# A change to a kernel

A Trainium2 kernel in raw Bass. Each change is traced through the code before it is run; then its result is given, and at the end why.

## The inputs

From the reference program:

~~~python
kernel_name = 'mk_seq_postln_d1_jaxref_r4_21fde0'
_drawn_inputs = setup_inputs
def setup_inputs(seed: int=0):
    np.random.seed(seed)
    _w = jnp.asarray
    def _L0_attn_setup():
        import jax, jax.numpy as jnp
        import numpy as np
        D_MODEL = 512
        NUM_HEADS = 16
        HEAD_DIM = D_MODEL // NUM_HEADS
        def _rotary(x, head_dim):
            T = x.shape[-2]
            pos = jnp.arange(T, dtype=jnp.float32)[:, None]
            dim = jnp.arange(head_dim // 2, dtype=jnp.float32)[None, :]
            angle = pos * (1.0 / jnp.power(10000.0, 2.0 * dim / head_dim))
            cos = jnp.cos(angle)
            sin = jnp.sin(angle)
            x1 = x[..., :head_dim // 2]
            x2 = x[..., head_dim // 2:]
            return jnp.concatenate([x1 * cos - x2 * sin, x2 * cos + x1 * sin], axis=-1)
        key = jax.random.key(seed)
        ks = jax.random.split(key, 9)
        B, T, D, H, HD = (2, 512, D_MODEL, NUM_HEADS, HEAD_DIM)
        s = 1.0 / np.sqrt(D)
        return {'x': jax.random.normal(ks[0], (B, T, D), jnp.float32), 'Wq': jax.random.normal(ks[1], (D, D), jnp.float32) * s, 'bq': jnp.zeros((D,), jnp.float32), 'Wk': jax.random.normal(ks[2], (D, HD), jnp.float32) * s, 'bk': jnp.zeros((HD,), jnp.float32), 'Wv': jax.random.normal(ks[3], (D, HD), jnp.float32) * s, 'bv': jnp.zeros((HD,), jnp.float32), 'Wo': jax.random.normal(ks[4], (D, D), jnp.float32) * s, 'bo': jnp.zeros((D,), jnp.float32)}
    _L0_attn_in = _L0_attn_setup()
    def _L0_ffn_setup():
        import jax, jax.numpy as jnp
        import numpy as np
        EPS = 1e-08
        def _quantize(w):
            gamma = jnp.mean(jnp.abs(w))
            return jnp.clip(jnp.round(w / (gamma + EPS)), -1.0, 1.0)
        def _bitlinear(x, w):
            return jnp.matmul(x, _quantize(w).T)
        key = jax.random.key(seed)
        k1, k2, k3, k4 = jax.random.split(key, 4)
        d, h = (512, 1408)
        x = jax.random.normal(k1, (4, 512, d), dtype=jnp.float32)
        w1 = jax.random.normal(k2, (h, d), dtype=jnp.float32)
        w2 = jax.random.normal(k3, (h, d), dtype=jnp.float32)
        w3 = jax.random.normal(k4, (d, h), dtype=jnp.float32)
        return {'x': x, 'w1': w1, 'w2': w2, 'w3': w3}
    _L0_ffn_in = _L0_ffn_setup()
    _d = {'L0_attn_x': _L0_attn_in['x'], 'L0_attn_Wq': _L0_attn_in['Wq'], 'L0_attn_bq': _L0_attn_in['bq'], 'L0_attn_Wk': _L0_attn_in['Wk'], 'L0_attn_bk': _L0_attn_in['bk'], 'L0_attn_Wv': _L0_attn_in['Wv'], 'L0_attn_bv': _L0_attn_in['bv'], 'L0_attn_Wo': _L0_attn_in['Wo'], 'L0_attn_bo': _L0_attn_in['bo'], 'L0_ffn_w1': _L0_ffn_in['w1'], 'L0_ffn_w2': _L0_ffn_in['w2'], 'L0_ffn_w3': _L0_ffn_in['w3']}
    _x0 = _d['L0_attn_x']
    _d['L0_attn_x'] = jax.random.normal(jax.random.fold_in(jax.random.key(seed), 1), (4, 512, 512), dtype=_x0.dtype)
    del _x0
    return _d
def setup_inputs(seed=0):
    import zlib
    import numpy as np
    out = dict(_drawn_inputs(seed))
    spreads = {'L0_attn_bq': (0.0, 0.553),
     'L0_attn_bk': (0.0, 0.764),
     'L0_attn_bv': (0.0, 0.1),
     'L0_attn_bo': (0.0, 0.1)}
    factors = {}
    for name, (base, spread) in spreads.items():
        noise = np.random.default_rng([zlib.crc32(name.encode()), seed]).standard_normal(out[name].shape)
        drawn = base * np.exp(spread * noise) if base else spread * noise
        out[name] = jnp.asarray(drawn.astype(out[name].dtype))
    for name, factor in factors.items():
        out[name] = (out[name] * factor).astype(out[name].dtype)
    return out
~~~

## The kernel

This version passes the check below. Parts that the changes do not touch are left out, as marked.

~~~python
from contextlib import ExitStack
import numpy as np
import concourse.bass as bass
from concourse import mybir
F32 = mybir.dt.float32
F32R = mybir.dt.float32r
F16 = mybir.dt.float16
ALU = mybir.AluOpType
ACT = mybir.ActivationFunctionType
AX = mybir.AxisListType
RADD = bass.bass_isa.ReduceOp.add
P = 128
B, T, D, H, F = 4, 512, 512, 16, 1408
HD = D // H
DT = D // P
TT = T // P
HG = H * HD // P
HPG = H // HG
FT = F // P
SCALE = float(HD) ** -0.5
LN_EPS = 1e-5
Q_EPS = 1e-8
H_SCALE = 32.0
G_SCALE = 2 * H_SCALE
PTR = HPG
QR = 2
PIECES = 4
SR = 3
UNITS = ["q0", "k", "q1", "q2", "q3"]
BESIDE = (["up0", "up1", "up2", "up3", "q2", "up4", "up5", "up6", "q3"]
          + [f"up{f}" for f in range(7, FT)] + ["", "dn0", "dn1"])
BESIDE += [""] * (H + 1 - len(BESIDE))
ABS_AT = [0, 2, 10]
QUANTISE_AT = list(range(1, 9)) + list(range(11, 15))
def bank_uses(bank):
    uses = ["q0", "q1", "ht0", "ht2"] if bank == "a" else ["k", "vp", "ht1", "vf", "ht3"]
    for h in range(H + 1):
        if h % HPG == 1 and h > HPG and bank == "a":
            uses.append(f"r{h // HPG - 1}")
        use = BESIDE[h]
        if use[:2] == "up" or (use[:1] == "q" and bank == "a"):
            uses.append(use)
        elif use[:2] == "dn" and (int(use[2:]) % 2 == 0) == (bank == "a"):
            uses.append(use)
    uses += ["dn2", f"r{HG - 1}", "wo0", "wo2"] if bank == "a" else ["dn3", "wo1", "wo3"]
    return uses
def at_use(bank, period, use):
    uses = bank_uses(bank)
    early = [u for u in uses if u[:2] not in ("ht", "up", "dn")]
    if isinstance(period, int) and period == 0:
        return early.index(use) + 1
    if isinstance(period, int) and period == B:
        late = [u for u in uses if u[:2] in ("ht", "up", "dn")]
        return len(early) + (B - 1) * len(uses) + late.index(use) + 1
    return len(early) + (period - 1) * len(uses) + uses.index(use) + 1
def layer(nc, xT, x, wq, small, wo, b_rows, w1, w2, w3, table, out):
    with ExitStack() as ctx:
        def sb(name, shape, dt=F32):
            return ctx.enter_context(nc.sbuf_tensor(name, shape, dt))
        def sem(name):
            return ctx.enter_context(nc.semaphore(name))
# ... lines 62 to 65 left out
        q1 = sb("q1", [P, DT * F], F16)
        q2 = sb("q2", [P, DT * F], F16)
        q3 = sb("q3", [P, FT * D], F16)
# ... lines 69 to 86 left out
        rT = sb("rT", [P, T])
        cx = sb("cx", [P, HG, T])
        stat = sb("stat", [P, 2, TT, 6])
        mv = sb("mv", [P, 2, TT, 2])
        rstd = sb("rstd", [P, 2, TT])
        nhalf = sb("nhalf", [P, 1])
        asum = sb("asum", [P, 3])
        atot = sb("atot", [P, 3])
        thr = sb("thr", [P, 3, 2])
        gT = late[:, 0:FT * T].bitcast(F16).rearrange("p (s f t) -> p s f t", s=2, f=FT)
        hT = late[:, FT * T:FT * T + DT * T].bitcast(F16).rearrange("p (s k t) -> p s k t", s=2, k=DT)
        h_sb = late[:, FT * T + DT * T:FT * T + 2 * DT * T].rearrange("p (t d) -> p t d", t=TT)
        xb = late[:, FT * T + 2 * DT * T:FT * T + 3 * DT * T].rearrange("p (t d) -> p t d", t=TT)
        wk_ld = small_sb[:, 0:DT * HD].rearrange("p (k d) -> p k d", k=DT)
# ... lines 101 to 106 left out
        stage = [late[:, n * DT * F:(n + 1) * DT * F] for n in (0, 1, 0)]
# ... lines 108 to 110 left out
        def bank(name):
            return ctx.enter_context(nc.psum_tensor(name, [P, 512], F32))
# ... lines 113 to 122 left out
        w_ffn = [sem(f"w_ffn{n}") for n in range(3)]
        abs_summed = sem("abs_summed")
        abs_total = sem("abs_total")
        thr_step = sem("thr_step")
        compared = sem("compared")
# ... lines 128 to 142 left out
        hi_done = sem("hi_done")
        lo_done = sem("lo_done")
# ... lines 145 to 168 left out
        def stand(engine):
            engine.sem_inc(stood, 1)
        def ain(b, use):
            return at_use("a", b, use)
        def bin_(b, use):
            return at_use("b", b, use)
        def wide(n):
            return (a_ps, a_filled, a_drained, ain) if n % 2 == 0 else (b_ps, b_filled, b_drained, bin_)
        def gated_tile(b, f):
            return raw[:, f % 2, :] if isinstance(b, int) else b_ps[:, :]
        def piece(ap, c):
            return ap[:, c * DT * F // PIECES:(c + 1) * DT * F // PIECES]
        block = ctx.enter_context(nc.Block())
        @block.sync
        def _(sp):
            sp.dma_start(wq_sb[:, :, :], wq.rearrange("(k p) n -> p k n", p=P)).then_inc(wq_in, 16)
            def stack(b, g):
                sp.wait_ge(lo_done, b * len(UNITS) + UNITS.index(f"q{g}") + 1)
                for j in range(HPG):
                    for r in range(4):
                        half = (hi, lo)[r % 2]
                        sp.dma_start(q_st[HD * r:HD * (r + 1), g % QR * HPG + j, :].bitcast(F32),
                                     half[HD * j:HD * (j + 1), :].bitcast(F32)).then_inc(q_in[j], 16)
            def period(b):
                first = isinstance(b, int)
                sp.dma_start(xT_sb[:, :, :].rearrange("p k t -> p (k t)"), xT[b, :, :]).then_inc(xT_in, 16)
                if first:
                    sp.wait_ge(xT_in, 16)
                    sp.dma_start(stage[0], w1).then_inc(w_ffn[0], 16)
                    sp.dma_start(wo_sb[:, :, :], wo.rearrange("(k p) n -> p k n", p=P)).then_inc(wo_in, 16)
                    sp.dma_start(stage[1], w2).then_inc(w_ffn[1], 16)
                stack(b, 0)
                stack(b, 1)
                if not first:
                    sp.wait_ge(normed, (b * 2 - 1) * TT)
                    stand(sp)
                    sp.dma_start(xb, x[b, :, :].rearrange("(t p) d -> p t d", p=P)).then_inc(x_in, 16)
                sp.wait_ge(scored, (b * H + HPG) * TT)
                stand(sp)
                stack(b, 2)
                if first:
                    sp.wait_ge(quantised, PIECES)
                    sp.dma_start(stage[2], w3).then_inc(w_ffn[2], 16)
                sp.wait_ge(scored, (b * H + 2 * HPG) * TT)
                stand(sp)
                stack(b, 3)
                if first:
                    sp.wait_ge(quantised, 2 * PIECES)
                    sp.dma_start(xb, x[b, :, :].rearrange("(t p) d -> p t d", p=P)).then_inc(x_in, 16)
                sp.wait_ge(a_filled, ain(b, "q3"))
                stand(sp)
            period(0)
            with sp.Fori(1, B) as b:
                period(b)
        @block.gpsimd
        def _(pool):
            pool.memset(nhalf[:, :], -0.5).then_inc(nhalf_set, 1)
            pool.wait_ge(nhalf_set, 1)
            def cosines(b, name):
                u = UNITS.index(name)
                if name == "k":
                    pool.wait_ge(b_drained, bin_(b, "k"))
                else:
                    pool.wait_ge(a_drained, ain(b, name))
                pool.wait_ge(rotated, b * len(UNITS) + u)
                pool.tensor_tensor(rot[:, 0, :], raw[:, u % 2, :], cos_sb, ALU.mult).then_inc(cos_done, 1)
            def total(n):
                pool.wait_ge(abs_summed, n + 1)
                pool.partition_all_reduce(atot[:, n:n + 1], asum[:, n:n + 1], P, RADD).then_inc(abs_total, 1)
            def rstds(c, ln):
                for t in range(TT):
                    n = (c * 2 + ln) * TT + t
                    pool.wait_ge(mv_done, n + 1)
                    stand(pool)
                    pool.tensor_scalar(rstd[:, ln, t:t + 1], mv[:, ln, t, 1:2], LN_EPS, None,
                                       ALU.add).then_inc(eps_added, 1)
                    pool.wait_ge(eps_added, n + 1)
                    pool.tensor_tensor(rstd[:, ln, t:t + 1], rstd[:, ln, t:t + 1], nhalf[:, :],
                                       ALU.pow).then_inc(rstd_done, 1)
            def store(c):
                for t in range(TT):
                    pool.wait_ge(normed, (c * 2 + 1) * TT + t + 1)
                    stand(pool)
                    pool.dma_start(out[c, t * P:(t + 1) * P, :], h_sb[:, t, :]).then_inc(stored, 16)
            def period(b):
                first = isinstance(b, int)
                cosines(b, "q0")
                cosines(b, "k")
                cosines(b, "q1")
                if first:
                    total(0)
                    total(1)
                cosines(b, "q2")
                cosines(b, "q3")
                if first:
                    total(2)
                pool.wait_ge(x_in, (b + 1) * 16)
                for t in range(TT):
                    pool.tensor_tensor(xb[:, t, :], xb[:, t, :], bo_sb, ALU.add).then_inc(bo_added, 1)
                if not first:
                    rstds(b - 1, 1)
                    store(b - 1)
                rstds(b, 0)
            pool.wait_ge(table_in, 16)
            pool.wait_ge(b_in, 16)
            period(0)
            with pool.Fori(1, B) as b:
                period(b)
            rstds(B - 1, 1)
            store(B - 1)
            pool.wait_ge(stored, B * TT * 16)
        @block.scalar
        def _(act):
            act.dma_start(small_sb[:, :], small).then_inc(small_in, 16)
            act.dma_start(table_sb[:, :], table).then_inc(table_in, 16)
            act.dma_start(b_sb[:, :], b_rows.partition_broadcast(P)).then_inc(b_in, 16)
            def unit(b, name):
                u = UNITS.index(name)
                seen = b * len(UNITS) + max(u - 1, 0)
                act.wait_ge(cos_done, seen)
                act.wait_ge(swapped, seen)
                if name == "k":
                    act.wait_ge(b_filled, bin_(b, name))
                    act.activation(raw[:, u % 2, :], b_ps[:, :], ACT.Identity,
                                   bias=bias[:, HG:HG + 1]).then_inc(b_drained, 1)
                else:
                    g = int(name[1:])
                    act.wait_ge(a_filled, ain(b, name))
                    act.activation(raw[:, u % 2, :], a_ps[:, :], ACT.Identity, bias=bias[:, g:g + 1],
                                   scale=-SCALE).then_inc(a_drained, 1)
            def h_high(b, t):
                ps, filled, drained, at = wide(t)
                act.wait_ge(filled, at(b, f"ht{t}"))
                act.activation(hT[:, 0, :, t * P:(t + 1) * P], ps[:, :].rearrange("p (k t) -> p k t", k=DT),
                               ACT.Copy, scale=H_SCALE).then_inc(h_hi, 1)
            def tanh(b, f):
                act.wait_ge(a_filled, ain(b, f"up{f}"))
                if f and isinstance(b, int):
                    act.wait_ge(b_drained, bin_(b, f"up{f - 1}"))
                elif f:
                    act.wait_ge(gated, (b - 1) * FT + f)
                act.activation(th[:, :], a_ps[:, :], ACT.Tanh, scale=0.5 / H_SCALE).then_inc(a_drained, 1)
            def g_high(b, f):
                if isinstance(b, int):
                    act.wait_ge(b_drained, bin_(b, f"up{f}"))
                else:
                    act.wait_ge(gated, (b - 1) * FT + f + 1)
                act.activation(gT[:, 0, f, :], gated_tile(b, f), ACT.Copy).then_inc(g_hi, 1)
            def exps(b, h, t):
                n = h * TT + t
                act.wait_ge(maxed, b * H * TT + n + 1)
                if t == 0:
                    act.wait_ge(transposed, b * H * TT + max(h - 1, 0) * TT)
                act.activation(p_sb[:, h % 2, t, :], s_ps[n % SR][:, :], ACT.Exp,
                               bias=sh_sb[:, n % (2 * SR):n % (2 * SR) + 1], scale=-1.0,
                               accum_out=sums[:, h, t:t + 1]).then_inc(expd, 1)
            def move(b, h, k):
                act.wait_ge(transposed, b * H * TT + h * TT + k + 1)
                if h >= PTR:
                    act.wait_ge(ctx_filled, b * HG + (h - PTR) // HPG + 1)
                act.activation(pt_sb[:, h % PTR, k, :], t_ps[k % 2][:, :], ACT.Copy).then_inc(pt_act, 1)
            def norm_row(b, g):
                act.wait_ge(a_filled, ain(b, f"r{g}"))
                act.wait_ge(ctx_done, b * HG + g)
                act.activation(rT[:, :], a_ps[:, :], ACT.Copy).then_inc(a_drained, 1)
            def period(b):
                first = isinstance(b, int)
                unit(b, "q0")
                unit(b, "k")
                act.wait_ge(b_filled, bin_(b, "vp"))
                act.activation(vp_sb, b_ps[:, :], ACT.Copy).then_inc(b_drained, 1)
                unit(b, "q1")
                if not first:
                    for t in range(TT):
                        h_high(b, t)
                owed = ""
                for h in range(H + 1):
                    use = BESIDE[h]
                    if first and use[:1] != "q":
                        use = ""
                    if owed:
                        g_high(b, int(owed[2:]))
                    if h < H:
                        exps(b, h, 0)
                        exps(b, h, 1)
                    owed = use if use[:2] == "up" else ""
                    if h % HPG == 1 and h > HPG:
                        norm_row(b, h // HPG - 1)
                    if h < H:
                        exps(b, h, 2)
                    if use[:2] == "up":
                        tanh(b, int(use[2:]))
                    if use[:1] == "q":
                        unit(b, use)
                    if h >= 1:
                        move(b, h - 1, 0)
                    if h < H:
                        exps(b, h, 3)
                    if h >= 1:
                        move(b, h - 1, 2)
                    if first and h in ABS_AT:
                        n = ABS_AT.index(h)
                        act.wait_ge(w_ffn[n], 16)
                        act.activation((q1, q2, q3)[n][:, :], stage[n], ACT.Abs,
                                       accum_out=asum[:, n:n + 1]).then_inc(abs_summed, 1)
                norm_row(b, HG - 1)
            act.wait_ge(bias_scaled, 1)
            period(0)
            with act.Fori(1, B) as b:
                period(b)
            for t in range(TT):
# ... lines 380 to 383 left out
        @block.vector
        def _(dve):
            dve.wait_ge(small_in, 16)
            dve.tensor_scalar(bias[:, 0:HG], bias[:, 0:HG], -SCALE, None, ALU.mult).then_inc(bias_scaled, 1)
            dve.tensor_copy(wk_sb[:, :, :, :], wk_ld.unsqueeze(2).broadcast_to([P, DT, HPG, HD])
                            ).then_inc(wk_repeated, 1)
            def thresholds(n):
                dve.wait_ge(abs_total, n + 1)
                dve.tensor_scalar(thr[:, n, 0:1], atot[:, n:n + 1], 1.0 / (D * F), Q_EPS, ALU.mult,
                                  ALU.add).then_inc(thr_step, 1)
                dve.wait_ge(thr_step, 3 * n + 1)
                dve.tensor_scalar(thr[:, n, 1:2], thr[:, n, 0:1], -0.5, None, ALU.mult).then_inc(thr_step, 1)
                dve.wait_ge(thr_step, 3 * n + 2)
                dve.tensor_scalar(thr[:, n, 0:1], thr[:, n, 0:1], 0.5, None, ALU.mult).then_inc(thr_step, 1)
                dve.wait_ge(thr_step, 3 * n + 3)
            def quantise(n, c):
                q, w = piece((q1, q2, q3)[n], c), piece(stage[n], c)
                dve.tensor_scalar(q, w, thr[:, n, 1:2], None, ALU.is_lt).then_inc(compared, 1)
                dve.wait_ge(compared, n * PIECES + c + 1)
                dve.scalar_tensor_tensor(out=q, in0=w, scalar=thr[:, n, 0:1], in1=q, op0=ALU.is_gt,
                                         op1=ALU.subtract).then_inc(quantised, 1)
            def unit(b, name):
                u = UNITS.index(name)
                n = b * len(UNITS) + u
                if name == "k":
                    dve.wait_ge(b_drained, bin_(b, "k"))
                else:
                    dve.wait_ge(a_drained, ain(b, name))
                dve.wait_ge(lo_done, n)
                stand(dve)
                dve.stream_shuffle(rot[:, 1, :], raw[:, u % 2, :],
                                   [(i + HD // 2) % HD for i in range(HD)]).then_inc(swapped, 1)
                dve.wait_ge(swapped, n + 1)
                dve.tensor_tensor(rot[:, 1, :], rot[:, 1, :], sin_sb, ALU.mult).then_inc(sin_done, 1)
                dve.wait_ge(sin_done, n + 1)
                dve.wait_ge(cos_done, n + 1)
                dve.tensor_tensor(rot[:, 1, :], rot[:, 0, :], rot[:, 1, :], ALU.add).then_inc(rotated, 1)
                dve.wait_ge(rotated, n + 1)
                if name == "k":
                    dve.tensor_copy(k_st[0:64, :], rot[0:64, 1, :]).then_inc(k_ready, 1)
                    dve.tensor_copy(k_st[64:128, :], rot[64:128, 1, :]).then_inc(hi_done, 1)
                    dve.wait_ge(hi_done, n + 1)
                    dve.tensor_tensor(k_st[64:128, :], rot[64:128, 1, :], k_st[64:128, :].bitcast(F32),
                                      ALU.subtract).then_inc(lo_done, 1)
                else:
                    g = int(name[1:])
                    for j in range(HPG):
                        dve.wait_ge(q_in[j], (b * HG + g) * 16 * 4)
                    dve.tensor_copy(hi[:, :], rot[:, 1, :]).then_inc(hi_done, 1)
                    dve.wait_ge(hi_done, n + 1)
                    dve.tensor_tensor(lo[:, :], rot[:, 1, :], hi[:, :].bitcast(F32),
                                      ALU.subtract).then_inc(lo_done, 1)
            def h_low(b, t):
                ps, filled, drained, at = wide(t)
                dve.wait_ge(h_hi, (b - 1) * TT + t + 1)
                dve.scalar_tensor_tensor(out=hT[:, 1, :, t * P:(t + 1) * P],
                                         in0=ps[:, :].rearrange("p (k t) -> p k t", k=DT), scalar=H_SCALE,
                                         in1=hT[:, 0, :, t * P:(t + 1) * P], op0=ALU.mult,
                                         op1=ALU.subtract).then_inc(drained, 1)
            def gate(b, f):
                dve.wait_ge(b_filled, bin_(b, f"up{f}"))
                dve.wait_ge(a_drained, ain(b, f"up{f}"))
                if isinstance(b, int):
                    if f >= 2:
                        dve.wait_ge(g_low_done, f - 1)
                    dve.scalar_tensor_tensor(out=raw[:, f % 2, :], in0=th[:, :], scalar=1.0, in1=b_ps[:, :],
                                             op0=ALU.add, op1=ALU.mult).then_inc(b_drained, 1)
                else:
                    dve.scalar_tensor_tensor(out=b_ps[:, :], in0=th[:, :], scalar=1.0, in1=b_ps[:, :],
                                             op0=ALU.add, op1=ALU.mult).then_inc(gated, 1)
            def g_low(b, f):
                dve.wait_ge(g_hi, (b - 1) * FT + f + 1)
                dve.tensor_tensor(gT[:, 1, f, :], gated_tile(b, f), gT[:, 0, f, :], ALU.subtract
                                  ).then_inc(g_low_done if isinstance(b, int) else b_drained, 1)
            def stats(c, ln, t, src):
                n = (c * 2 + ln) * TT + t
                dve.bn_stats(stat[:, ln, t, :], src[:, t, :]).then_inc(stat_done, 1)
                dve.wait_ge(stat_done, n + 1)
                stand(dve)
                dve.bn_aggr(mv[:, ln, t, :], stat[:, ln, t, :]).then_inc(mv_done, 1)
            def norm(c, ln, t, src):
                dve.wait_ge(rstd_done, (c * 2 + ln) * TT + t + 1)
                dve.tensor_scalar(h_sb[:, t, :], src[:, t, :], mv[:, ln, t, 0:1], rstd[:, ln, t:t + 1],
                                  ALU.subtract, ALU.mult).then_inc(normed, 1)
            def ffn_out(b, t):
                ps, filled, drained, at = wide(t)
                dve.wait_ge(filled, at(b, f"dn{t}"))
                dve.scalar_tensor_tensor(out=h_sb[:, t, :], in0=ps[:, :], scalar=1.0 / G_SCALE, in1=h_sb[:, t, :],
                                         op0=ALU.mult, op1=ALU.add).then_inc(drained, 1)
                dve.wait_ge(drained, at(b, f"dn{t}"))
                stats(b - 1, 1, t, h_sb)
            def row_max(b, h, t):
                n = h * TT + t
                dve.wait_ge(scored, b * H * TT + n + 1)
                dve.tensor_reduce(sh_sb[:, n % (2 * SR):n % (2 * SR) + 1], s_ps[n % SR][:, :], AX.X,
                                  ALU.min).then_inc(maxed, 1)
            def move(b, h, k):
                dve.wait_ge(transposed, b * H * TT + h * TT + k + 1)
                if h >= PTR:
                    dve.wait_ge(ctx_filled, b * HG + (h - PTR) // HPG + 1)
                dve.tensor_copy(pt_sb[:, h % PTR, k, :], t_ps[k % 2][:, :]).then_inc(pt_dve, 1)
            def reciprocals(b, g):
                dve.wait_ge(expd, b * H * TT + (g + 1) * HPG * TT)
                hs = slice(g * HPG, (g + 1) * HPG)
                dve.wait_ge(rexp_done, b * HG + g)
                dve.reciprocal(rc[:, hs, :], sums[:, hs, :]).then_inc(recip_done, 1)
                dve.wait_ge(recip_done, b * HG + g + 1)
                dve.tensor_copy(rexp[:, :, :, :], rc[:, hs, :].rearrange("p j t -> p t j").unsqueeze(3)
                                .broadcast_to([P, TT, HPG, HD])).then_inc(rexp_done, 1)
            def normalise(b, g):
                dve.wait_ge(ctx_filled, b * HG + g + 1)
                dve.wait_ge(a_drained, ain(b, f"r{g}"))
                dve.tensor_tensor(cx[:, g, :], c_ps[:, :], rT[:, :], ALU.mult).then_inc(ctx_done, 1)
            def period(b):
                first = isinstance(b, int)
                if first:
                    dve.wait_ge(table_in, 16)
                unit(b, "q0")
                unit(b, "k")
                if first:
                    dve.wait_ge(b_in, 16)
                else:
                    h_low(b, 0)
                    h_low(b, 1)
                dve.wait_ge(b_filled, bin_(b, "vf"))
                dve.tensor_tensor(v_sb[:, :, :], b_ps[:, 0:TT * HD].rearrange("p (t d) -> p t d", t=TT),
                                  bv_sb.unsqueeze(1).broadcast_to([P, TT, HD]), ALU.add
                                  ).then_inc(b_drained, 1)
                if not first:
                    h_low(b, 2)
                    h_low(b, 3)
                unit(b, "q1")
                owed = ""
                for h in range(H + 1):
                    use = BESIDE[h]
                    if first and use[:1] != "q":
                        use = ""
                    if h < H:
                        row_max(b, h, 0)
                    if owed:
                        g_low(b, int(owed[2:]))
                    if h < H:
                        row_max(b, h, 1)
                        row_max(b, h, 2)
                    if h % HPG == 0 and h:
                        reciprocals(b, h // HPG - 1)
                    owed = use if use[:2] == "up" else ""
                    if h >= 1:
                        move(b, h - 1, 1)
                    if h % HPG == 1 and h > HPG:
                        normalise(b, h // HPG - 1)
                    if h < H:
                        row_max(b, h, 3)
                    if use[:2] == "up":
                        gate(b, int(use[2:]))
                    if h >= 1:
                        move(b, h - 1, 3)
                    if use[:1] == "q":
                        unit(b, use)
                    if use[:2] == "dn":
                        ffn_out(b, int(use[2:]))
                    if first and h in QUANTISE_AT:
                        n, c = divmod(QUANTISE_AT.index(h), PIECES)
                        if c == 0:
                            thresholds(n)
                        quantise(n, c)
                if not first:
                    norm(b - 1, 1, 0, h_sb)
                    norm(b - 1, 1, 1, h_sb)
                    ffn_out(b, 2)
                normalise(b, HG - 1)
                if not first:
                    ffn_out(b, 3)
                    norm(b - 1, 1, 2, h_sb)
                    norm(b - 1, 1, 3, h_sb)
                dve.wait_ge(normed, b * 2 * TT)
                for t in range(TT):
                    ps, filled, drained, at = wide(t)
                    dve.wait_ge(bo_added, b * TT + t + 1)
                    dve.wait_ge(filled, at(b, f"wo{t}"))
                    dve.tensor_tensor(xb[:, t, :], ps[:, :], xb[:, t, :], ALU.add).then_inc(drained, 1)
                    dve.wait_ge(drained, at(b, f"wo{t}"))
                    stats(b, 0, t, xb)
                    if t == 1:
# ... lines 568 to 585 left out
        def _(pe):
            pe.wait_ge(wq_in, 16)
            def project_q(b, g):
                pe.wait_ge(a_drained, ain(b, f"q{g}") - 1)
                for k in range(DT):
                    mm = pe.matmul(a_ps[:, :], wq_sb[:, k, g * P:(g + 1) * P], xT_sb[:, k, :],
                                   start=(k == 0), stop=(k == DT - 1))
                mm.then_inc(a_filled, 1)
            def turn_h(b, t):
                ps, filled, drained, at = wide(t)
                pe.wait_ge(normed, (b - 1) * 2 * TT + t + 1)
                pe.wait_ge(drained, at(b, f"ht{t}") - 1)
                for k in range(DT):
                    mm = pe.transpose(ps[:, k * P:(k + 1) * P], h_sb[:, t, k * P:(k + 1) * P], id_sb)
                mm.then_inc(filled, 1)
            def up(b, f, half):
                ps, filled, drained, at = wide(half)
                w = (q1v, q2v)[half]
                if f == 0 and half == 0:
                    pe.wait_ge(b_drained, bin_(b, "ht3"))
                pe.wait_ge(drained, at(b, f"up{f}") - 1)
                for k in range(DT):
                    for s in range(2):
                        mm = pe.matmul(ps[:, :], w[:, k, f * P:(f + 1) * P], hT[:, s, k, :],
                                       start=(k == 0 and s == 0), stop=(k == DT - 1 and s == 1))
                mm.then_inc(filled, 1)
            def down(b, t):
                ps, filled, drained, at = wide(t)
                pe.wait_ge(drained, at(b, f"dn{t}") - 1)
                for f in range(FT):
                    if t == 0 and isinstance(b, int):
                        pe.wait_ge(g_low_done, f + 1)
                    elif t == 0:
                        pe.wait_ge(b_drained, bin_(b, f"up{f}"))
                    for s in range(2):
                        mm = pe.matmul(ps[:, :], gT[:, s, f, t * P:(t + 1) * P], q3v[:, f, :],
                                       start=(f == 0 and s == 0), stop=(f == FT - 1 and s == 1))
                mm.then_inc(filled, 1)
            def score(b, h, t):
                n = h * TT + t
                pe.wait_ge(expd, b * H * TT + max(n - SR + 1, 0))
                if t == 0:
                    pe.wait_ge(q_in[h % HPG], (b * HG + h // HPG + 1) * 16 * 4)
                if n == 0:
                    pe.wait_ge(lo_done, b * len(UNITS) + UNITS.index("k") + 1)
                pe.matmul(s_ps[n % SR][:, :], q_st[:, h % (QR * HPG), t * P:(t + 1) * P], k_st[:, :],
                          start=True, stop=True).then_inc(scored, 1)
            def turn(b, h, k):
                pe.wait_ge(expd, b * H * TT + (h + 1) * TT)
                if k % 2 == 0:
                    pe.wait_ge(pt_act, b * H * 2 + h * 2 + k // 2)
                else:
                    pe.wait_ge(pt_dve, b * H * 2 + h * 2 + k // 2)
                for t in range(TT):
                    mm = pe.transpose(t_ps[k % 2][:, t * P:(t + 1) * P], p_sb[:, h % 2, t, k * P:(k + 1) * P],
                                      id_sb)
                mm.then_inc(transposed, 1)
            def context(b, g):
                pe.wait_ge(rexp_done, b * HG + g + 1)
                pe.wait_ge(a_drained, ain(b, f"r{g}") - 1)
                for t in range(TT):
                    mm = pe.transpose(a_ps[:, t * P:(t + 1) * P], rexp[:, t, :, :].rearrange("p j d -> p (j d)"),
                                      id_sb)
                mm.then_inc(a_filled, 1)
                pe.wait_ge(ctx_done, b * HG + g)
                pe.wait_ge(pt_act, b * H * 2 + (g + 1) * HPG * 2)
                pe.wait_ge(pt_dve, b * H * 2 + (g + 1) * HPG * 2)
                for k in range(TT):
                    for j in range(HPG):
                        mm = pe.matmul(c_ps[HD * j:HD * (j + 1), :], v_sb[:, k, :],
                                       pt_sb[:, (g * HPG + j) % PTR, k, :], start=(k == 0), stop=(k == TT - 1))
                mm.then_inc(ctx_filled, 1)
            def period(b):
# ... lines 659 to 680 left out
                for t in range(TT):
                    mm = pe.matmul(b_ps[:, t * HD:(t + 1) * HD], vp_sb[:, t * P:(t + 1) * P], eye4_sb,
                                   start=True, stop=True)
                mm.then_inc(b_filled, 1)
                if not first:
                    turn_h(b, 2)
                    turn_h(b, 3)
                for h in range(H + 1):
# ... lines 689 to 703 left out
                        turn(b, h - 1, 1)
                    if h < H:
                        score(b, h, 3)
                    if use[:2] == "up":
                        up(b, int(use[2:]), 1)
                    if use[:2] == "dn":
                        down(b, int(use[2:]))
                    if h >= 1:
                        turn(b, h - 1, 2)
                        turn(b, h - 1, 3)
                if not first:
                    down(b, 2)
                context(b, HG - 1)
                if not first:
                    down(b, 3)
                if first:
                    pe.wait_ge(wo_in, 16)
                for t in range(TT):
                    ps, filled, drained, at = wide(t)
                    pe.wait_ge(drained, at(b, f"wo{t}") - 1)
                    for g in range(HG):
                        if t == 0:
                            pe.wait_ge(ctx_done, b * HG + g + 1)
                        mm = pe.matmul(ps[:, :], cx[:, g, t * P:(t + 1) * P], wo_sb[:, g, :],
                                       start=(g == 0), stop=(g == HG - 1))
                    mm.then_inc(filled, 1)
            period(0)
            pe.wait_ge(quantised, 3 * PIECES)
            with pe.Fori(1, B) as b:
                period(b)
# ... lines 734 to 740 left out
def table():
    f32 = np.float32
    pairs = np.arange(HD // 2, dtype=f32)
    step = (f32(1) / np.power(f32(10000), f32(2) * pairs / f32(HD))).astype(f32)
    angle = (np.arange(T, dtype=f32)[:, None] * step[None, :]).T
    cos, sin = np.cos(angle).astype(f32), np.sin(angle).astype(f32)
    return np.concatenate([np.tile(np.concatenate([cos, cos]), (HPG, 1)),
                           np.tile(np.concatenate([-sin, sin]), (HPG, 1)),
                           np.eye(P, dtype=f32), np.tile(np.eye(HD, dtype=f32), (HPG, 1))], axis=1)
def kernel(L0_attn_x, L0_attn_Wq, L0_attn_bq, L0_attn_Wk, L0_attn_bk, L0_attn_Wv, L0_attn_bv, L0_attn_Wo,
# ... lines 751 to 753 left out
    def rows(a, tiles):
        return np.ascontiguousarray(a.reshape(tiles, P, -1).transpose(1, 0, 2).reshape(P, -1))
    x = np.asarray(L0_attn_x)
    arrays = {
# ... lines 758 to 760 left out
        "small": np.concatenate([rows(np.asarray(L0_attn_Wk), DT), rows(np.asarray(L0_attn_Wv), DT),
                                 np.asarray(L0_attn_bq).reshape(HG, P).T,
                                 np.tile(np.asarray(L0_attn_bk), HPG).reshape(P, 1)], axis=1),
# ... lines 764 to 771 left out
    aps = [nc.dram_tensor(f"in_{n}", a.shape, mybir.dt.from_np(a.dtype), kind="ExternalInput").ap()
           for n, a in arrays.items()]
    out = nc.dram_tensor("out", (B, T, D), F32, kind="ExternalOutput").ap()
# ... lines 775 to 778 left out
~~~

## The check

Each version is built for the chip and then run in the instruction-level simulator with its race detector on. The run must end, and the outputs must be finite and agree with the reference within bounds. A version can fail by a data race, a semaphore race, a deadlock, NaN or inf, wrong values, a read of memory that it has not written, or a refusal by the build. The simulator fills memory that was never written with NaN and refuses most reads of bytes that still belong to an earlier tile.

## Change 1, to the kernel above

~~~diff
--- before.py
+++ after.py
@@ -28,10 +28,10 @@
 SR = 3
 UNITS = ["q0", "k", "q1", "q2", "q3"]
 BESIDE = (["up0", "up1", "up2", "up3", "q2", "up4", "up5", "up6", "q3"]
-          + [f"up{f}" for f in range(7, FT)] + ["", "dn0", "dn1"])
-BESIDE += [""] * (H + 1 - len(BESIDE))
-ABS_AT = [0, 2, 10]
-QUANTISE_AT = list(range(1, 9)) + list(range(11, 15))
+          + [f"up{f}" for f in range(7, FT)] + ["dn0", "dn1", "dn2", "dn3"])
+DOWN_CUT = 7
+ABS_AT = [0, 0, 1, 1, 2, 3, 4, 5, 9, 9, 10, 10]
+QUANTISE_AT = [2, 3, 4, 5, 6, 7, 8, 9, 11, 12, 13, 14]
 def bank_uses(bank):
     uses = ["q0", "q1", "ht0", "ht2"] if bank == "a" else ["k", "vp", "ht1", "vf", "ht3"]
     for h in range(H + 1):
@@ -42,7 +42,7 @@
             uses.append(use)
         elif use[:2] == "dn" and (int(use[2:]) % 2 == 0) == (bank == "a"):
             uses.append(use)
-    uses += ["dn2", f"r{HG - 1}", "wo0", "wo2"] if bank == "a" else ["dn3", "wo1", "wo3"]
+    uses += [f"r{HG - 1}", "wo0", "wo2"] if bank == "a" else ["wo1", "wo3"]
     return uses
 def at_use(bank, period, use):
     uses = bank_uses(bank)
@@ -90,8 +90,8 @@
         mv = sb("mv", [P, 2, TT, 2])
         rstd = sb("rstd", [P, 2, TT])
         nhalf = sb("nhalf", [P, 1])
-        asum = sb("asum", [P, 3])
-        atot = sb("atot", [P, 3])
+        asum = sb("asum", [P, 3, PIECES])
+        atot = sb("atot", [P, 3, PIECES])
         thr = sb("thr", [P, 3, 2])
         gT = late[:, 0:FT * T].bitcast(F16).rearrange("p (s f t) -> p s f t", s=2, f=FT)
         hT = late[:, FT * T:FT * T + DT * T].bitcast(F16).rearrange("p (s k t) -> p s k t", s=2, k=DT)
@@ -183,10 +183,12 @@
         def _(sp):
             sp.dma_start(wq_sb[:, :, :], wq.rearrange("(k p) n -> p k n", p=P)).then_inc(wq_in, 16)
             def stack(b, g):
-                sp.wait_ge(lo_done, b * len(UNITS) + UNITS.index(f"q{g}") + 1)
+                sp.wait_ge(hi_done, b * len(UNITS) + UNITS.index(f"q{g}") + 1)
                 for j in range(HPG):
-                    for r in range(4):
+                    for r in (0, 2, 1, 3):
                         half = (hi, lo)[r % 2]
+                        if j == 0 and r == 1:
+                            sp.wait_ge(lo_done, b * len(UNITS) + UNITS.index(f"q{g}") + 1)
                         sp.dma_start(q_st[HD * r:HD * (r + 1), g % QR * HPG + j, :].bitcast(F32),
                                      half[HD * j:HD * (j + 1), :].bitcast(F32)).then_inc(q_in[j], 16)
             def period(b):
@@ -194,11 +196,14 @@
                 sp.dma_start(xT_sb[:, :, :].rearrange("p k t -> p (k t)"), xT[b, :, :]).then_inc(xT_in, 16)
                 if first:
                     sp.wait_ge(xT_in, 16)
-                    sp.dma_start(stage[0], w1).then_inc(w_ffn[0], 16)
+                    sp.dma_start(stage[0][:, 0:DT * F // 2], w1[:, 0:DT * F // 2]).then_inc(w_ffn[0], 16)
+                stack(b, 0)
+                if first:
+                    sp.dma_start(stage[0][:, DT * F // 2:], w1[:, DT * F // 2:]).then_inc(w_ffn[0], 16)
+                    sp.dma_start(stage[1], w2).then_inc(w_ffn[1], 16)
+                stack(b, 1)
+                if first:
                     sp.dma_start(wo_sb[:, :, :], wo.rearrange("(k p) n -> p k n", p=P)).then_inc(wo_in, 16)
-                    sp.dma_start(stage[1], w2).then_inc(w_ffn[1], 16)
-                stack(b, 0)
-                stack(b, 1)
                 if not first:
                     sp.wait_ge(normed, (b * 2 - 1) * TT)
                     stand(sp)
@@ -232,9 +237,24 @@
                     pool.wait_ge(a_drained, ain(b, name))
                 pool.wait_ge(rotated, b * len(UNITS) + u)
                 pool.tensor_tensor(rot[:, 0, :], raw[:, u % 2, :], cos_sb, ALU.mult).then_inc(cos_done, 1)
-            def total(n):
-                pool.wait_ge(abs_summed, n + 1)
-                pool.partition_all_reduce(atot[:, n:n + 1], asum[:, n:n + 1], P, RADD).then_inc(abs_total, 1)
+            def thresholds(n):
+                pool.wait_ge(abs_summed, (n + 1) * PIECES)
+                pool.partition_all_reduce(atot[:, n, :], asum[:, n, :], P, RADD).then_inc(abs_total, 1)
+                pool.wait_ge(abs_total, n + 1)
+                pool.tensor_tensor(atot[:, n, 0:2], atot[:, n, 0:2], atot[:, n, 2:4], ALU.add).then_inc(thr_step, 1)
+                pool.wait_ge(thr_step, 5 * n + 1)
+                pool.tensor_tensor(atot[:, n, 0:1], atot[:, n, 0:1], atot[:, n, 1:2], ALU.add).then_inc(thr_step, 1)
+                pool.wait_ge(thr_step, 5 * n + 2)
+                pool.tensor_scalar(thr[:, n, 0:1], atot[:, n, 0:1], 1.0 / (D * F), Q_EPS, ALU.mult,
+                                   ALU.add).then_inc(thr_step, 1)
+                pool.wait_ge(thr_step, 5 * n + 3)
+                pool.tensor_scalar(thr[:, n, 1:2], thr[:, n, 0:1], -0.5, None, ALU.mult).then_inc(thr_step, 1)
+                pool.wait_ge(thr_step, 5 * n + 4)
+                pool.tensor_scalar(thr[:, n, 0:1], thr[:, n, 0:1], 0.5, None, ALU.mult).then_inc(thr_step, 1)
+                pool.wait_ge(thr_step, 5 * n + 5)
+            def below(n, c):
+                pool.tensor_scalar(piece((q1, q2, q3)[n], c), piece(stage[n], c), thr[:, n, 1:2], None,
+                                   ALU.is_lt).then_inc(compared, 1)
             def rstds(c, ln):
                 for t in range(TT):
                     n = (c * 2 + ln) * TT + t
@@ -256,12 +276,23 @@
                 cosines(b, "k")
                 cosines(b, "q1")
                 if first:
-                    total(0)
-                    total(1)
+                    thresholds(0)
+                    below(0, 0)
+                    below(0, 1)
                 cosines(b, "q2")
+                if first:
+                    below(0, 2)
+                    below(0, 3)
+                    thresholds(1)
+                    below(1, 0)
+                    below(1, 1)
                 cosines(b, "q3")
                 if first:
-                    total(2)
+                    below(1, 2)
+                    below(1, 3)
+                    thresholds(2)
+                    for c in range(PIECES):
+                        below(2, c)
                 pool.wait_ge(x_in, (b + 1) * 16)
                 for t in range(TT):
                     pool.tensor_tensor(xb[:, t, :], xb[:, t, :], bo_sb, ALU.add).then_inc(bo_added, 1)
@@ -327,6 +358,14 @@
                 if h >= PTR:
                     act.wait_ge(ctx_filled, b * HG + (h - PTR) // HPG + 1)
                 act.activation(pt_sb[:, h % PTR, k, :], t_ps[k % 2][:, :], ACT.Copy).then_inc(pt_act, 1)
+            def abs_sum(i):
+                n, c = divmod(i, PIECES)
+                if c == 0:
+                    act.wait_ge(w_ffn[n], 16)
+                if i == PIECES // 2:
+                    act.wait_ge(w_ffn[n], 32)
+                act.activation(piece((q1, q2, q3)[n], c), piece(stage[n], c), ACT.Abs,
+                               accum_out=asum[:, n, c:c + 1]).then_inc(abs_summed, 1)
             def norm_row(b, g):
                 act.wait_ge(a_filled, ain(b, f"r{g}"))
                 act.wait_ge(ctx_done, b * HG + g)
@@ -367,10 +406,8 @@
                     if h >= 1:
                         move(b, h - 1, 2)
                     if first and h in ABS_AT:
-                        n = ABS_AT.index(h)
-                        act.wait_ge(w_ffn[n], 16)
-                        act.activation((q1, q2, q3)[n][:, :], stage[n], ACT.Abs,
-                                       accum_out=asum[:, n:n + 1]).then_inc(abs_summed, 1)
+                        for i in range(ABS_AT.count(h)):
+                            abs_sum(ABS_AT.index(h) + i)
                 norm_row(b, HG - 1)
             act.wait_ge(bias_scaled, 1)
             period(0)
@@ -387,22 +424,12 @@
             dve.tensor_scalar(bias[:, 0:HG], bias[:, 0:HG], -SCALE, None, ALU.mult).then_inc(bias_scaled, 1)
             dve.tensor_copy(wk_sb[:, :, :, :], wk_ld.unsqueeze(2).broadcast_to([P, DT, HPG, HD])
                             ).then_inc(wk_repeated, 1)
-            def thresholds(n):
-                dve.wait_ge(abs_total, n + 1)
-                dve.tensor_scalar(thr[:, n, 0:1], atot[:, n:n + 1], 1.0 / (D * F), Q_EPS, ALU.mult,
-                                  ALU.add).then_inc(thr_step, 1)
-                dve.wait_ge(thr_step, 3 * n + 1)
-                dve.tensor_scalar(thr[:, n, 1:2], thr[:, n, 0:1], -0.5, None, ALU.mult).then_inc(thr_step, 1)
-                dve.wait_ge(thr_step, 3 * n + 2)
-                dve.tensor_scalar(thr[:, n, 0:1], thr[:, n, 0:1], 0.5, None, ALU.mult).then_inc(thr_step, 1)
-                dve.wait_ge(thr_step, 3 * n + 3)
             def quantise(n, c):
                 q, w = piece((q1, q2, q3)[n], c), piece(stage[n], c)
-                dve.tensor_scalar(q, w, thr[:, n, 1:2], None, ALU.is_lt).then_inc(compared, 1)
                 dve.wait_ge(compared, n * PIECES + c + 1)
                 dve.scalar_tensor_tensor(out=q, in0=w, scalar=thr[:, n, 0:1], in1=q, op0=ALU.is_gt,
                                          op1=ALU.subtract).then_inc(quantised, 1)
-            def unit(b, name):
+            def pairs(b, name):
                 u = UNITS.index(name)
                 n = b * len(UNITS) + u
                 if name == "k":
@@ -415,9 +442,13 @@
                                    [(i + HD // 2) % HD for i in range(HD)]).then_inc(swapped, 1)
                 dve.wait_ge(swapped, n + 1)
                 dve.tensor_tensor(rot[:, 1, :], rot[:, 1, :], sin_sb, ALU.mult).then_inc(sin_done, 1)
+            def rotate(b, name):
+                n = b * len(UNITS) + UNITS.index(name)
                 dve.wait_ge(sin_done, n + 1)
                 dve.wait_ge(cos_done, n + 1)
                 dve.tensor_tensor(rot[:, 1, :], rot[:, 0, :], rot[:, 1, :], ALU.add).then_inc(rotated, 1)
+            def halves(b, name):
+                n = b * len(UNITS) + UNITS.index(name)
                 dve.wait_ge(rotated, n + 1)
                 if name == "k":
                     dve.tensor_copy(k_st[0:64, :], rot[0:64, 1, :]).then_inc(k_ready, 1)
@@ -498,8 +529,10 @@
                 first = isinstance(b, int)
                 if first:
                     dve.wait_ge(table_in, 16)
-                unit(b, "q0")
-                unit(b, "k")
+                for name in ("q0", "k"):
+                    pairs(b, name)
+                    rotate(b, name)
+                    halves(b, name)
                 if first:
                     dve.wait_ge(b_in, 16)
                 else:
@@ -512,7 +545,8 @@
                 if not first:
                     h_low(b, 2)
                     h_low(b, 3)
-                unit(b, "q1")
+                pairs(b, "q1")
+                rotate(b, "q1")
                 owed = ""
                 for h in range(H + 1):
                     use = BESIDE[h]
@@ -522,6 +556,10 @@
                         row_max(b, h, 0)
                     if owed:
                         g_low(b, int(owed[2:]))
+                    if h and BESIDE[h - 1][:1] == "q":
+                        rotate(b, BESIDE[h - 1])
+                    if h > 1 and BESIDE[h - 2][:1] == "q":
+                        halves(b, BESIDE[h - 2])
                     if h < H:
                         row_max(b, h, 1)
                         row_max(b, h, 2)
@@ -536,26 +574,24 @@
                         row_max(b, h, 3)
                     if use[:2] == "up":
                         gate(b, int(use[2:]))
+                    if use[:1] == "q":
+                        pairs(b, use)
+                    if h == 1:
+                        halves(b, "q1")
+                    if first and h in QUANTISE_AT:
+                        quantise(*divmod(QUANTISE_AT.index(h), PIECES))
                     if h >= 1:
                         move(b, h - 1, 3)
-                    if use[:1] == "q":
-                        unit(b, use)
-                    if use[:2] == "dn":
-                        ffn_out(b, int(use[2:]))
-                    if first and h in QUANTISE_AT:
-                        n, c = divmod(QUANTISE_AT.index(h), PIECES)
-                        if c == 0:
-                            thresholds(n)
-                        quantise(n, c)
-                if not first:
-                    norm(b - 1, 1, 0, h_sb)
-                    norm(b - 1, 1, 1, h_sb)
-                    ffn_out(b, 2)
+                    if use[:2] == "dn" and h < H:
+                        t = int(use[2:])
+                        ffn_out(b, t)
+                        if t:
+                            norm(b - 1, 1, t - 1, h_sb)
                 normalise(b, HG - 1)
                 if not first:
-                    ffn_out(b, 3)
-                    norm(b - 1, 1, 2, h_sb)
-                    norm(b - 1, 1, 3, h_sb)
+                    ffn_out(b, TT - 1)
+                    norm(b - 1, 1, TT - 2, h_sb)
+                    norm(b - 1, 1, TT - 1, h_sb)
                 dve.wait_ge(normed, b * 2 * TT)
                 for t in range(TT):
                     ps, filled, drained, at = wide(t)
@@ -609,10 +645,11 @@
                         mm = pe.matmul(ps[:, :], w[:, k, f * P:(f + 1) * P], hT[:, s, k, :],
                                        start=(k == 0 and s == 0), stop=(k == DT - 1 and s == 1))
                 mm.then_inc(filled, 1)
-            def down(b, t):
+            def down(b, t, tiles=range(FT)):
                 ps, filled, drained, at = wide(t)
-                pe.wait_ge(drained, at(b, f"dn{t}") - 1)
-                for f in range(FT):
+                if tiles[0] == 0:
+                    pe.wait_ge(drained, at(b, f"dn{t}") - 1)
+                for f in tiles:
                     if t == 0 and isinstance(b, int):
                         pe.wait_ge(g_low_done, f + 1)
                     elif t == 0:
@@ -620,7 +657,8 @@
                     for s in range(2):
                         mm = pe.matmul(ps[:, :], gT[:, s, f, t * P:(t + 1) * P], q3v[:, f, :],
                                        start=(f == 0 and s == 0), stop=(f == FT - 1 and s == 1))
-                mm.then_inc(filled, 1)
+                if tiles[-1] == FT - 1:
+                    mm.then_inc(filled, 1)
             def score(b, h, t):
                 n = h * TT + t
                 pe.wait_ge(expd, b * H * TT + max(n - SR + 1, 0))
@@ -707,15 +745,13 @@
                     if use[:2] == "up":
                         up(b, int(use[2:]), 1)
                     if use[:2] == "dn":
-                        down(b, int(use[2:]))
+                        down(b, int(use[2:]), range(FT) if h < H else range(DOWN_CUT))
                     if h >= 1:
                         turn(b, h - 1, 2)
                         turn(b, h - 1, 3)
-                if not first:
-                    down(b, 2)
                 context(b, HG - 1)
                 if not first:
-                    down(b, 3)
+                    down(b, TT - 1, range(DOWN_CUT, FT))
                 if first:
                     pe.wait_ge(wo_in, 16)
                 for t in range(TT):
~~~

### Trace

1. Hunks in order:
   - `BESIDE` gains dn0..dn3 at h=13..16; new `DOWN_CUT`; `ABS_AT` and `QUANTISE_AT` are rewritten.
   - `bank_uses` drops the trailing dn2 and dn3.
   - `asum` and `atot` become [P,3,4].
   - `stack` waits on `hi_done`, then on `lo_done`, with row order 0,2,1,3.
   - The w1 load is split in two, both on `w_ffn[0]`; the w2 and wo loads move.
   - Pool takes `thresholds` and the `is_lt` compare (`below`).
   - ACT gets `abs_sum`, by pieces.
   - DVE `unit` becomes `pairs`, `rotate` and `halves`; `quantise`, `ffn_out` and `norm` move.
   - PE `down` takes a tile range.

2. Bank counts. `BESIDE` has 9+4+4=17 entries, so h runs 0..16 with dn3 at 16. Bank a: h=13 gives r2 then dn0, h=15 gives dn2, then r3, wo0, wo2. Bank b: h=14 gives dn1, h=16 gives dn3, then wo1, wo3. PE issues tiles 0..6 of dn3 at h=16, then `context(b, HG - 1)` on a_ps and c_ps, then tiles 7..10 into b_ps. Nothing else goes to b_ps between, `start` is set only at f=0, and `filled` rises only at f=10. DVE reads it after `normalise`. The counts agree.

3. `stack`: is `hi` or `lo` read early or overwritten? For j=0, rows 0 and 2 read `hi` after `hi_done >= 5b+u+1`; row 1 first waits on `lo_done`. Later j issue after that. `halves` waits for each `q_in[j] >= (4b+g)*64` before writing `hi`, so group g's 16 DMAs cannot begin before group g-1's have fully landed. Each 64 on `q_in[j]` therefore has one set of contributors. Safe.

4. Split unit. For q1, `pairs` and `rotate` run before the loop and `halves` at h=1. For q2, `pairs` is at h=4, `rotate` at h=5, `halves` at h=6; q3 at 8, 9, 10. `pairs(q2)` waits for `lo_done >= 5b+3`, met at h=1. `cosines(q2)` needs `rotated >= 3`, given by q1's rotate. `rot[:,1]` is rewritten only after `lo_done`. `score(b,4,0)` needs stack 1, whose halves come at h=1; stack 2 (heads 8 on) comes after h=6. No cycle appears here.

5. Pool against DVE, period 0. `abs_sum` i=0..11 run at h=0,0,1,1,2,3,4,5,9,9,10,10; `ABS_AT.index(h) + i` gives 0,1 then 2,3, then 4..7, then 8..11. `quantise(0,0)` at h=2 needs `compared >= 1`, after four sums by h=1. `quantise(0,2)` at h=4 needs `compared >= 3`, which follows `cosines(q2)`; that needs ACT's `unit(q2)` at h=4, for which DVE has already issued row_max up to (4,3). `quantise(1,0)` at h=6 needs sums 4..7, done at h=5. `quantise(1,2)` at h=8 resembles h=4. `quantise(2,0)` at h=11 follows the sums of h=10. PE's placement of q2 is partly left out (kernel, period); no printed cycle.

6. Stage reuse. w3 lands in `stage[0]`'s bytes after `quantised >= 4`; each quantise follows its `compared`, and that follows all of `abs_summed`, so ACT and Pool reads are finished. xb begins at float 5632+4096=9728, inside stage[1] (5632..11263), and its load waits for `quantised >= 8`. Closed by those waits.

7. Pool operands: all in SBUF, small [P,1..4] slices, an fp16 output from fp32 with a pointer scalar. `thr_step` goes 5n+1..5n+5 with a wait after each. The threshold sum (c0+c2)+(c1+c3) is the total; `atot[:, n, 0:1]` is ordered by these waits. `norm(b-1,1,t-1)` at h=14, 15 waits for Pool's rstd, which needs x_in and stats already issued; `store` follows the norms. No cycle.

8. `w_ffn[0]`. SP issues `stage[0][:, 0:DT * F // 2]` with +16, then `stack(b, 0)`, then the second half with +16 on the same semaphore. ACT's `abs_sum(0)` does `wait_ge(w_ffn[n], 16)` and reads piece 0, `abs_sum(1)` reads piece 1 (together columns 0..2815), and at i=2 ACT waits for 32. Question: can the second DMA's increments arrive before the first DMA has landed? Between the two issues SP waits for only `hi_done >= 1` and `lo_done >= 1`, which come from DVE's q0 unit. Those depend on xT, Wq, the table and the bias, none on w_ffn[0]. SP does not wait for 16.

9. Does ACT's own position order it? `abs_sum(0)` follows exps of head 0, which needs q_in >= 64, so stack 0's sixteen DMAs have landed. The second-half load is issued straight after them, and nothing makes it follow ACT's wait on 16. The second-half load is thus unordered with that wait. Under the Trainium skill's DMA page a DMA counts up from up to 16 engines that finish independently, completion is not FIFO per issuing engine, and two DMAs in flight on one semaphore can satisfy a wait before the first has landed. By the count alone, twelve increments of the first and four of the second also make 16.

10. The wait for 32 is sound, since it needs everything. `w_ffn[1]` and `w_ffn[2]` each have one DMA. The partial wait for 16 is the sole such case among the changed lines.

11. Weighing. Bank order, slot reuse, quantise order and split accumulation hold on the printed lines. The likely fault is structural: the threshold 16 on `w_ffn[0]` has two contributors, unordered with each other, whatever the actual timing. An unordered read of the first half would be its consequence, and the first-met description would be the semaphore wait itself. The forecast is a semaphore race report on `w_ffn[0]`, with a data race on stage[0] as second possibility.

Verdict before the run: it fails with a semaphore race (chance of passing: 10 in 100).

### Result

The version passed the check.

## Why change 1 passed

A near version was refused by the build:

~~~text
AssertionError: tensor_tensor on nc.gpsimd: is_lt with in0 dt.float32, in1 dt.float32 and out dt.float16 has no Pool-engine datapath: with a floating-point out the Pool engine runs only pow, or add, subtract and mult on floating-point inputs (neuron-cc: NCC_IBIR766 "the Pool engine only supports pow/add/subtract/mult for float TensorTensor", or NCC_IXCG966 / NCC_IXCG083 when in0 is a 32- or 64-bit integer); use nc.vector.tensor_tensor
  line 228, in layer: @block.gpsimd
  line 306, in _: period(0)
  line 281, in period: below(0, 0)
  line 257, in below: pool.tensor_tensor(piece((q1, q2, q3)[n], c), w, thr[:, n, 1:2].broadcast_to(w.shape),
~~~

From that version to this one:

~~~diff
--- before.py
+++ after.py
@@ -254,6 +254,5 @@
                 pool.wait_ge(thr_step, 5 * n + 5)
             def below(n, c):
-                w = piece(stage[n], c)
-                pool.tensor_tensor(piece((q1, q2, q3)[n], c), w, thr[:, n, 1:2].broadcast_to(w.shape),
+                pool.tensor_scalar(piece((q1, q2, q3)[n], c), piece(stage[n], c), thr[:, n, 1:2], None,
                                    ALU.is_lt).then_inc(compared, 1)
             def rstds(c, ln):
~~~

The most fragile new item is the compare moved from DVE to Pool. It holds because `below` issues `pool.tensor_scalar(..., thr[:, n, 1:2], None, ALU.is_lt)`. The near version used `pool.tensor_tensor` with `is_lt`, and the build refused it: with a floating-point output, Pool's tensor_tensor runs only pow, or add, subtract and mult on floating-point inputs. That rule comes from the message. That the tensor_scalar form is accepted comes from this result. `thresholds` uses tensor_tensor only with `ALU.add`, inside the rule.

Order also holds. `below` follows `wait_ge(thr_step, 5 * n + 5)`, which lies behind `abs_summed >= (n + 1) * PIECES`, so ACT has finished writing q and reading the stage. DVE's `quantise` waits `compared, n * PIECES + c + 1`.

The split w1 load also passed the simulator. Both halves add 16 to `w_ffn[0]`, while `abs_sum(0)` waits for only 16. No printed line makes SP wait for the first half before it issues the second. ACT reaches that wait only behind `q_in[0]` at 64, whose four DMAs SP issued after the first half; no message says how the simulator judged it. The Trainium skill's DMA page says two DMAs in flight on one semaphore can meet a wait before the first has landed; the chip was not run. The earlier kernel had one DMA on `w_ffn[0]`, which protected the same wait.

The trace in hindsight. Steps 8, 9 and 11 turned two loads on one semaphore into a forecast of a checker report. That SP does not wait for the first half between the two loads is real in the code, but step 11 did not weigh that ACT reaches its wait only behind `q_in[0]` at 64, whose four DMAs SP issued after the first half; the run reported nothing.

Step 9 has a false count. `exps` of head 0 needs `score`, which waits `q_in[h % HPG]` for 64. That is the four DMAs of j=0, not "stack 0's sixteen DMAs".

Step 7 called the Pool operands legal from memory space and shape, and never tested `ALU.is_lt` against the instruction that carries it, which is what separates this version from the refused one. The code shows `is_lt` in a tensor_scalar and only `ALU.add` in the new tensor_tensor lines. The bank, quantise-order and stage-reuse counts of steps 2, 5 and 6 stand.

To carry over. When an operation moves to Pool, check the pair of instruction form and ALU op with its output dtype, not only memory and shape.
